# A change to a kernel

A Trainium2 kernel in raw Bass. Each change is traced through the code before it is run; then its result is given, and at the end why.

## The inputs

From the reference program:

~~~python
kernel_name = 'mk_macaron_d2_jaxref_r8_c3f962'
~~~

The reference program's inputs, by name, type and shape:

~~~text
L0_attn_x: float32 [16, 256, 128]
L0_attn_norm1_w: float32 [128]
L0_attn_Wx: float32 [128, 128]
L0_attn_Wy: float32 [128, 128]
L0_attn_conv_w: float32 [4, 128]
L0_attn_conv_b: float32 [128]
L0_attn_Wi: float32 [128, 128]
L0_attn_Wa: float32 [128, 128]
L0_attn_lam: float32 [128]
L0_attn_Wo: float32 [128, 128]
L0_attn_norm2_w: float32 [128]
L0_attn_Wg: float32 [128, 512]
L0_attn_Wu: float32 [128, 512]
L0_attn_Wd: float32 [512, 128]
L0_ffn_weight_q: int8 [128, 128]
L0_ffn_weight_scale: float32 [128]
L0_ffn_bias: float32 [128]
L1_attn_Wq: float32 [128, 128]
L1_attn_bq: float32 [128]
L1_attn_Wk: float32 [128, 128]
L1_attn_bk: float32 [128]
L1_attn_Wv: float32 [128, 128]
L1_attn_bv: float32 [128]
L1_attn_Wg: float32 [128, 128]
L1_attn_bg: float32 [128]
L1_attn_Wo: float32 [128, 128]
L1_attn_bo: float32 [128]
L1_ffn_Wg_s: float32 [256, 128]
L1_ffn_Wu_s: float32 [256, 128]
L1_ffn_Wd_s: float32 [128, 256]
L1_ffn_Wg: float32 [8, 256, 128]
L1_ffn_Wu: float32 [8, 256, 128]
L1_ffn_Wd: float32 [8, 128, 256]
L1_ffn_Wr: float32 [8, 128]
L1_ffn_rb: float32 [8]
~~~

## The kernel

This version passes the check below. Parts that the changes do not touch are left out, as marked.

~~~python
from contextlib import ExitStack
import concourse.bass as bass
from concourse import mybir
ALU = mybir.AluOpType
ACT = mybir.ActivationFunctionType
AX = mybir.AxisListType
ENG = mybir.EngineType
F32 = mybir.dt.float32
BF16 = mybir.dt.bfloat16
I32 = mybir.dt.int32
U8 = mybir.dt.uint8
P = 128
B, S, D = 16, 256, 128
TOKENS = B * S
GROUP = 512
TILES = GROUP // P
UNITS = TOKENS // GROUP
PAIRS = UNITS // 2
# ... lines 19 to 46 left out
R_WS, R_QB, R_BV, R_BO, R_RB = 0, P, 2 * P, 3 * P, 4 * P
NROWS = 4 * P + E_ROUTED
# ... lines 49 to 52 left out
def macaron_kernel(nc, x_in, wq64, cols_in, rows_in, l0_sq, l0_gu, l0_dn, l1_sq, moe_gu, moe_dn, moe_r,
                   consts_in, masks_in, rows_by_expert, rows_done, out):
    with ExitStack() as ctx:
# ... lines 56 to 59 left out
        def sem(name):
            return ctx.enter_context(nc.semaphore(name))
# ... lines 62 to 65 left out
        rows = sb("rows", [P, NROWS])
# ... lines 67 to 83 left out
        result_rows = consts[:, K_TOKEN:K_AWAY].rearrange("p (r u t) -> p r u t", r=TOP_K, u=UNITS)
        half_qb = sb("half_qb", [P, P])
# ... lines 86 to 90 left out
        def ln_set(name):
            return {k: sb(f"{name}_{k}", [P, UNITS, TILES] + ([6] if k == "stats" else []))
                    for k in ("stats", "msum", "mdif", "m2", "mean", "var", "ve", "rstd", "shift")}
        lq, lf, lr, lg = ln_set("lq"), ln_set("lf"), ln_set("lr"), ln_set("lg")
        xmax = sb("xmax", [P, UNITS, TILES])
        xmin = sb("xmin", [P, UNITS, TILES])
        amax = sb("amax", [P, UNITS, TILES])
        qs = sb("qs", [P, UNITS, TILES])
        qinv = sb("qinv", [P, UNITS, TILES])
        qscale = sb("qscale", [P, UNITS, TILES])
# ... lines 101 to 103 left out
        ms = sb("ms", [P, UNITS, TILES])
        r1 = sb("r1", [P, UNITS, TILES])
        r2 = sb("r2", [P, UNITS, TILES])
        ss = sb("ss", [P, UNITS, TILES])
# ... lines 108 to 132 left out
        first2 = two("first2", [P, TOP_K, TILES, E_ROUTED])
        slot = two("slot", [P, TILES, E_ROUTED])
        slotf = two("slotf", [P, TOP_K, TILES, E_ROUTED])
        scoref = two("scoref", [P, TOP_K, TILES, E_ROUTED])
        sidx = two("sidx", [P, TOP_K * TILES], I32)
        carry = two("carry", [P, E_ALL])
        egate = two("egate", [P, GROUP])
        ehid = two("ehid", [P, IJ, GROUP])
        taken = sb("taken", [P, E_ALL])
        cnt = sb("cnt", [P, E_ROUTED])
        tl = sb("tl", [P, 2, E_ROUTED])
        ready = sb("ready", [P, E_ROUTED])
        avail = sb("avail", [P, E_ROUTED])
        cum = sb("cum", [P, E_ROUTED])
        step = sb("step", [P, E_ROUTED])
        skip = sb("skip", [P, E_ROUTED])
        unused = sb("unused", [P, LAST_WAVE])
        cmp = sb("cmp", [P, WIDEST, E_ROUTED])
        cmpt = sb("cmpt", [P, WIDEST, E_ROUTED])
        etabf = sb("etabf", [P, LAST_WAVE])
        stab = sb("stab", [P, WIDEST])
        rtabf = sb("rtabf", [P, LAST_WAVE])
        beyond = sb("beyond", [P, LAST_WAVE])
        first_end = sb("first_end", [P, 1])
        etab = two("etab", [P, NT], I32)
        rtab = two("rtab", [P, NT], I32)
        away_of = sb("away_of", [P, LAST_WAVE], I32)
        tin = [sb(f"tin{k}", [P, ROW]) for k in range(RING)]
        tin_dst = [tin[k][:, :].bitcast(I32)[:, ROW_DST:ROW_DST + 1] for k in range(RING)]
        tdst = sb("tdst", [P, RING], I32)
        tout = sb("tout", [P, RING, P])
        twt = [sb(f"twt{k}", [P, 2, INNER]) for k in range(WRING)]
        tint = [sb(f"tint{k}", [P, P]) for k in range(TURNS)]
        tsil = [sb(f"tsil{k}", [P, INNER]) for k in range(TURNS)]
        thidt = [sb(f"thidt{k}", [P, IJ, P]) for k in range(TURNS)]
        gxt = [xc[h][:, :, :].rearrange("p b s -> p (b s)") for h in range(2)]
        at = two("at", [P, GROUP])
        across = two("across", [P, SEQS, P])
        tseg = two("tseg", [P, GROUP])
        tseg2 = two("tseg2", [P, GROUP // 2])
        got = [hid[k // 2][:, 2 * (k % 2):2 * (k % 2) + 2, :] for k in range(4)]
        bank = [ctx.enter_context(nc.psum_tensor(f"bank{i}", [P, GROUP], F32)) for i in range(8)]
        FB_BANK, M_BANK, Q_BANK, R_BANK, E_BANK = 2, 3, 5, 6, 7
        s_first = sem("s_first"); s_xin = {i: sem(f"s_xin{i}") for i in range(1, PAIRS - 1)}
        s_load = sem("s_load"); s_load2 = sem("s_load2"); s_act_const = sem("s_act_const")
        s_const = sem("s_const"); s_pool_const = sem("s_pool_const"); s_zfill = sem("s_zfill")
        s_cw = sem("s_cw"); s_dv = sem("s_dv"); s_pl = sem("s_pl"); s_ac = sem("s_ac")
        s_qve = sem("s_qve"); s_qroot = sem("s_qroot"); s_qmul = sem("s_qmul"); s_qi = sem("s_qi"); s_qtr = sem("s_qtr")
        s_qit = sem("s_qit"); s_qy = sem("s_qy"); s_qxb = sem("s_qxb"); s_xq = sem("s_xq")
        s_fve = sem("s_fve"); s_fr1 = sem("s_fr1"); s_frstd = sem("s_frstd"); s_t = sem("s_t"); s_ttr = sem("s_ttr")
        s_tx = sem("s_tx"); s_xb = sem("s_xb"); s_conv = sem("s_conv"); s_y = sem("s_y"); s_yb = sem("s_yb")
        s_ga = sem("s_ga"); s_sa = sem("s_sa"); s_gi = sem("s_gi"); s_si = sem("s_si"); s_a = sem("s_a"); s_a2 = sem("s_a2")
        s_om = sem("s_om"); s_sq = sem("s_sq"); s_ix = sem("s_ix"); s_b = sem("s_b"); s_scan = sem("s_scan"); s_hy = sem("s_hy")
        s_mix = sem("s_mix"); s_fxn = sem("s_fxn"); s_h1 = sem("s_h1"); s_ss = sem("s_ss"); s_s2 = sem("s_s2"); s_xh = sem("s_xh")
        s_u = sem("s_u"); s_utr = sem("s_utr"); s_ut = sem("s_ut")
        s_fg = sem("s_fg"); s_gelu = sem("s_gelu"); s_fu = sem("s_fu"); s_hid = sem("s_hid"); s_ffn = sem("s_ffn"); s_xl = sem("s_xl")
        s_rve = sem("s_rve"); s_rroot = sem("s_rroot"); s_rxn = sem("s_rxn"); s_rtr = sem("s_rtr"); s_rxt = sem("s_rxt")
        s_rl = sem("s_rl"); s_rlb = sem("s_rlb"); s_pr = sem("s_pr"); s_first2 = sem("s_first2"); s_pref = sem("s_pref")
        s_slot = sem("s_slot"); s_idx = sem("s_idx"); s_rows = sem("s_rows"); s_carry = sem("s_carry"); s_table = sem("s_table")
        s_scat = [sem(f"s_scat{h}") for h in range(2)]
        s_sg = sem("s_sg"); s_silu = sem("s_silu"); s_su = sem("s_su"); s_sh = sem("s_sh"); s_sd = sem("s_sd"); s_xsh = sem("s_xsh")
        s_in = [sem(f"s_in{k}") for k in range(RING)]
        s_st = [sem(f"s_st{k}") for k in range(RING)]
        s_wt = [sem(f"s_wt{k}") for k in range(WRING)]
        s_tt = sem("s_tt"); s_ttc = sem("s_ttc"); s_tgu = sem("s_tgu"); s_tsil = sem("s_tsil")
        s_thid = sem("s_thid"); s_tdn = sem("s_tdn"); s_tyc = sem("s_tyc"); s_tdst = sem("s_tdst")
        s_got = [sem(f"s_got{u}") for u in range(UNITS)]; s_add = sem("s_add")
        s_gve = sem("s_gve"); s_groot = sem("s_groot"); s_gxn = sem("s_gxn"); s_gtr = sem("s_gtr"); s_gx = sem("s_gx")
        s_gk = sem("s_gk"); s_gks = sem("s_gks"); s_gg = sem("s_gg"); s_ggs = sem("s_ggs"); s_gq = sem("s_gq")
        s_gqs = sem("s_gqs"); s_gv = sem("s_gv"); s_vb = sem("s_vb")
        s_q0 = sem("s_q0"); s_dg = sem("s_dg"); s_lvl = [sem(f"s_lvl{h}") for h in range(2)]
        s_upd = [sem(f"s_upd{h}") for h in range(2)]; s_pred = [sem(f"s_pred{h}") for h in range(2)]
        s_cross = sem("s_cross"); s_cc = sem("s_cc"); s_o = sem("s_o"); s_oc = sem("s_oc"); s_op = sem("s_op")
        s_xbo = sem("s_xbo"); s_x = sem("s_x"); s_out = sem("s_out")
        FIRST, LOADS = 5, 6
        SCAT = 16 * TOP_K * TILES
        ZERO_ROWS, ZERO_PARTS = 11, REGION // (11 * P)
        ZERO_FILLS = ZERO_PARTS * E_ROUTED + 1
        counted = {"dve": 0, "pool": 0, "act": 0}
        def dve_step(dve, ins):
            counted["dve"] += 1
            ins.then_inc(s_dv, 1)
            dve.wait_ge(s_dv, counted["dve"])
        def pool_step(pool, ins):
            counted["pool"] += 1
            ins.then_inc(s_pl, 1)
            pool.wait_ge(s_pl, counted["pool"])
        def act_step(act, ins):
            counted["act"] += 1
            ins.then_inc(s_ac, 1)
            act.wait_ge(s_ac, counted["act"])
        def xu(u):
            return x[:, u // 2, u % 2, :]
        def xg(u):
            return xu(u).rearrange("p (t d) -> p t d", t=TILES)
        def tiled(ap):
            return ap.rearrange("p (t d) -> p t d", t=TILES)
        def seqs(ap):
            return ap.rearrange("p (b s) -> p b s", b=SEQS)
        def n(u, p=0):
            return UNITS * p + (u + 1)
        def pair(i, p=0):
            return PAIRS * p + (i + 1)
        def tile_mm(pe, ps, lhs, rhs, w=P):
            for t in range(TILES):
                m = pe.matmul(ps[:, t * w:(t + 1) * w], lhs[:, t * P:(t + 1) * P], rhs, start=True, stop=True)
            return m
        def transposes(pe, ps, src, idn):
            for t in range(TILES):
                m = pe.transpose(ps[:, t * P:(t + 1) * P], src[:, t, 0:P], idn)
            return m
        def ln_stats(dve, ln, u):
            for t in range(TILES):
                m = dve.bn_stats(ln["stats"][:, u, t, :], xg(u)[:, t, :])
            counted["dve"] += 1
            m.then_inc(s_dv, 1)
        def ln_moments(dve, ln, i, counter):
            of = slice(2 * i, 2 * i + 2)
            stats = ln["stats"]
            dve.wait_ge(s_dv, counted["dve"])
            dve.tensor_tensor(ln["msum"][:, of, :], stats[:, of, :, 1], stats[:, of, :, 4], ALU.add)
            dve.tensor_tensor(ln["mdif"][:, of, :], stats[:, of, :, 1], stats[:, of, :, 4], ALU.subtract)
# ... lines 255 to 269 left out
                                               neg_half[:, :].rearrange("p (u t) -> p u t", u=2), ALU.mult))
            return pool.tensor_tensor(ln["shift"][:, of, :], ln["shift"][:, of, :], scale[:, of, :], ALU.mult)
        def ln_apply_scalar(act, ln, u, scale, dst):
            for t in range(TILES):
                m = act.activation(dst[:, t, 0:D], xg(u)[:, t, :], ACT.Identity, scale=scale[:, u, t:t + 1],
                                   bias=ln["shift"][:, u, t:t + 1])
            return m
        def q_ready(dve, u, p):
            if p:
                dve.wait_ge(s_xl, n(u))
            elif u // 2 == PAIRS - 1:
                dve.wait_ge(s_load, 16 * LOADS)
            elif u >= 2:
                dve.wait_ge(s_xin[u // 2], 16)
        def q_stats_vector(dve, u, p):
            q_ready(dve, u, p)
            ln_stats(dve, lq, u)
        def q_limits_vector(dve, u, p):
            q_ready(dve, u, p)
            dve.tensor_reduce(xmax[:, u, :], xg(u), AX.X, ALU.max)
            m = dve.tensor_reduce(xmin[:, u, :], xg(u), AX.X, ALU.min)
            counted["dve"] += 1
            m.then_inc(s_dv, 1)
        def q_mom_vector(dve, i, p):
            of = slice(2 * i, 2 * i + 2)
            ln_moments(dve, lq, i, s_qve)
            dve.tensor_tensor(xmax[:, of, :], xmax[:, of, :], lq["mean"][:, of, :], ALU.subtract)
            dve_step(dve, dve.tensor_tensor(xmin[:, of, :], lq["mean"][:, of, :], xmin[:, of, :], ALU.subtract))
            dve_step(dve, dve.tensor_tensor(amax[:, of, :], xmax[:, of, :], xmin[:, of, :], ALU.max))
        def q_root_gpsimd(pool, i, p):
            pool.wait_ge(s_qve, pair(i, p))
            ln_root(pool, lq, i).then_inc(s_qroot, 1)
        def q_par_vector(dve, i, p):
            of = slice(2 * i, 2 * i + 2)
            dve.wait_ge(s_qroot, pair(i, p))
            dve_step(dve, dve.tensor_tensor(amax[:, of, :], amax[:, of, :], lq["rstd"][:, of, :], ALU.mult))
            dve_step(dve, dve.tensor_scalar(qs[:, of, :], amax[:, of, :], Q_EPS, 1.0 / 127.0, ALU.max, ALU.mult))
            dve_step(dve, dve.reciprocal(qinv[:, of, :], qs[:, of, :]))
            dve_step(dve, dve.tensor_tensor(qscale[:, of, :], qinv[:, of, :], lq["rstd"][:, of, :], ALU.mult))
        def q_scale_vector(dve, u, p):
            for t in range(TILES):
                m = dve.tensor_scalar(qt[u % 2][:, t, :], xg(u)[:, t, :], lq["mean"][:, u, t:t + 1],
                                      qscale[:, u, t:t + 1], ALU.subtract, ALU.mult)
            m.then_inc(s_qmul, 1)
        def q_bias_gpsimd(pool, u, p):
# ... lines 315 to 321 stand in the diff
            if n(u, p) > 2:
                dve.wait_ge(s_qtr, n(u, p) - 2)
            dve.tensor_scalar(qi[h][:, :, :], qt[h][:, :, :], MAGIC, -MAGIC, ALU.add, ALU.add).then_inc(s_qi, 1)
        def q_turn_tensor(pe, u, p):
            pe.wait_ge(s_qi, n(u, p))
            if n(u, p) > 1:
                pe.wait_ge(s_xq, n(u, p) - 1)
            transposes(pe, bank[Q_BANK][:, 0:GROUP // 2].bitcast(BF16), qi[u % 2], ident_bf[:, :]).then_inc(s_qtr, 1)
        def q_copy_scalar(act, u, p):
            act.wait_ge(s_qtr, n(u, p))
            if n(u, p) > 2:
                act.wait_ge(s_qy, n(u, p) - 2)
            act.activation(qit[u % 2][:, :], bank[Q_BANK][:, 0:GROUP // 2].bitcast(BF16), ACT.Copy).then_inc(s_qit, 1)
        def q_mul_tensor(pe, u, p):
            pe.wait_ge(s_qit, n(u, p))
# ... lines 337 to 343 stand in the diff
            m.then_inc(s_xq, 1)
        def f_stats_vector(dve, u):
            dve.wait_ge(s_xq, n(u))
            ln_stats(dve, lf, u)
        def f_mom_vector(dve, i):
            of = slice(2 * i, 2 * i + 2)
            ln_moments(dve, lf, i, s_fve)
            dve.tensor_scalar(ms[:, of, :], lf["var"][:, of, :], 1.0 + RMS_EPS, RMS_EPS * LN_EPS, ALU.mult, ALU.add).then_inc(s_fve, 1)
        def f_root_gpsimd(pool, i):
            of = slice(2 * i, 2 * i + 2)
            pool.wait_ge(s_fve, 2 * pair(i))
            pool_step(pool, to_power(pool, r1[:, of, :], ms[:, of, :]))
            ln_shift(pool, lf, i, r1).then_inc(s_fr1, 1)
        def f_rstd_gpsimd(pool, i):
            pool.wait_ge(s_fve, 2 * pair(i))
            ln_root(pool, lf, i).then_inc(s_frstd, 1)
        def f_norm_scalar(act, u):
            act.wait_ge(s_fr1, pair(u // 2))
            if u >= 2:
                act.wait_ge(s_ttr, n(u) - 2)
            ln_apply_scalar(act, lf, u, r1, tt[u % 2]).then_inc(s_t, 1)
        def f_turn_tensor(pe, u):
            pe.wait_ge(s_t, n(u))
            if u >= 2:
                pe.wait_ge(s_si, n(u) - 2)
            transposes(pe, bank[u % 2], tt[u % 2], ident).then_inc(s_ttr, 1)
        def f_tx_scalar(act, u):
            act.wait_ge(s_ttr, n(u))
            if u >= 2:
                act.wait_ge(s_y, n(u) - 2)
            act.activation(xp[u % 2][:, :, PAD:], seqs(bank[u % 2][:, :]), ACT.Copy).then_inc(s_tx, 1)
        def f_xb_tensor(pe, u):
            if u == 0:
                pe.wait_ge(s_const, 2)
            pe.wait_ge(s_tx, n(u))
            for k in range(TAPS):
                m = pe.matmul(bank[u % 2][:, :], w_conv[:, k, :], xp[u % 2][:, :, k:k + S], start=(k == 0), stop=(k == PAD))
            m.then_inc(s_xb, 1)
        def f_xc_scalar(act, u):
            act.wait_ge(s_xb, n(u))
            if u >= 2:
                act.wait_ge(s_ix, n(u) - 2)
            act.activation(xc[u % 2][:, :, :], seqs(bank[u % 2][:, :]), ACT.Identity, bias=cols[:, CB:CB + 1]).then_inc(s_conv, 1)
        def f_y_tensor(pe, u):
            pe.wait_ge(s_conv, n(u))
# ... lines 389 to 431 left out
        def f_b_gpsimd(pool, u):
            h = u % 2
            pool.wait_ge(s_sq, n(u))
            pool.wait_ge(s_ix, n(u))
            pool.tensor_tensor(bufB[h][:, :], bufD[h][:, :], bufB[h][:, :], ALU.mult).then_inc(s_b, 1)
# ... lines 437 to 455 left out
        def f_apply_vector(dve, u):
# ... lines 457 to 460 left out
            for t in range(TILES):
                m = dve.tensor_scalar(h1[u % 2][:, t, :], xg(u)[:, t, :], lf["mean"][:, u, t:t + 1], lf["rstd"][:, u, t:t + 1],
# ... lines 463 to 481 left out
        def f_xh_gpsimd(pool, u):
            pool.wait_ge(s_h1, n(u))
            pool.tensor_tensor(xg(u), xg(u), h1[u % 2][:, :, :], ALU.add).then_inc(s_xh, 1)
# ... lines 485 to 536 left out
        def r_stats_vector(dve, u, p):
            if p:
                dve.wait_ge(s_x, n(u))
            else:
                dve.wait_ge(s_xq, n(u, 1))
# ... lines 542 to 566 left out
        def r_bias_vector(dve, u, p):
            dve.wait_ge(s_rl, n(u, p))
            dve.tensor_tensor(probs[u % 2][:, :, :],
                              bank[R_BANK][:, 0:TILES * E_ROUTED].rearrange("p (t e) -> p t e", t=TILES),
                              rows[:, None, R_RB:R_RB + E_ROUTED].to_broadcast([P, TILES, E_ROUTED]),
# ... lines 572 to 575 left out
        def r_rank_vector(dve, u, p):
# ... lines 577 to 580 left out
            pj = probs[h][:, :, None, :].to_broadcast(every)
            pe_ = probs[h][:, :, :, None].to_broadcast(every)
            dve.tensor_tensor(above[h][:, :, :, :], pj, pe_, ALU.is_gt)
            dve_step(dve, dve.tensor_tensor(equal[h][:, :, :, :], pj, pe_, ALU.is_equal))
            dve_step(dve, dve.tensor_tensor(equal[h][:, :, :, :], equal[h][:, :, :, :],
                                            lower[:, None, :, :].to_broadcast(every), ALU.mult))
# ... lines 587 to 604 left out
        def r_slot_vector(dve, u, p):
# ... lines 606 to 610 left out
            dve.tensor_tensor(slot[h][:, :, :], pref[:, 0:TILES, :],
                              carry[h][:, None, 0:E_ROUTED].to_broadcast([P, TILES, E_ROUTED]), ALU.add)
# ... lines 613 to 618 left out
            dve_step(dve, dve.tensor_tensor(slotf[h][:, :, :, :], first2[h][:, :, :, :],
                                            slot[h][:, None, :, :].to_broadcast([P, TOP_K, TILES, E_ROUTED]), ALU.mult))
# ... lines 621 to 628 left out
        def r_scatter_gpsimd(pool, u, p, r):
# ... lines 630 to 634 left out
            pool.sem_inc(s_carry, 1)
# ... lines 636 to 639 left out
        def table_vector(dve, p, w):
# ... lines 641 to 643 left out
            def over_e(a):
                return a[:, None, :].to_broadcast([P, wide, E_ROUTED])
            if w == 0:
                dve_step(dve, dve.memset(taken[:, :], 0.0))
            dve.wait_ge(s_slot, WAVE_UNITS[w] + 1 + (UNITS + 1) * p)
# ... lines 649 to 658 left out
            dve_step(dve, dve.tensor_tensor(cmp[:, 0:wide, :],
                                            consts[:, K_J128:K_J128 + wide, None].to_broadcast([P, wide, E_ROUTED]),
# ... lines 661 to 674 left out
        def away_vector(dve, p):
# ... lines 676 to 684 left out
            dve_step(dve, dve.tensor_tensor(cmpt[:, 0:wide, :], cmp[:, 0:wide, :],
                                            step[:, None, :].to_broadcast([P, wide, E_ROUTED]), ALU.mult))
# ... lines 687 to 772 left out
        def x_tensor(pe, p, s):
            b = IO_BANKS[p][s]
            before = last_with(IO_BANKS[p], s)
            if before is None:
                if p == 0:
                    pe.wait_ge(s_si, UNITS)
                    pe.wait_ge(s_ut, UNITS)
                else:
                    pe.wait_ge(s_tyc, NT)
                    if s:
                        pe.wait_ge(s_x, UNITS)
# ... lines 784 to 803 left out
            if s >= LAG_UP and s - LAG_UP < NT:
# ... lines 805 to 809 left out
                elif p == 0 and j:
                    pe.wait_ge(s_xl, UNITS)
# ... lines 812 to 854 left out
        def t_store_gpsimd(pool, p, j):
            g = p * NT + j
            pool.wait_ge(s_tyc, g + 1)
            dst = tin_dst[g % RING]
            if j >= TAIL:
                pool.wait_ge(s_tdst, (NT - TAIL) * p + j - TAIL + 1)
                dst = tdst[:, g % RING:g % RING + 1]
            pool.sem_inc(s_carry, 1)
            pool.indirect_dma_start(out=rows_done, out_offset=bass.IndirectOffsetOnAxis(ap=dst, axis=0),
                                    in_=tout[:, g % RING, :], in_offset=None).then_inc(s_st[g % RING], 16)
        def t_stored_sync(sp_, p):
            for k in range(RING):
                sp_.wait_ge(s_st[k], 16 * len(range(k, NT * (p + 1), RING)))
        late = [[bufA[0], bufB[0]], [bufA[1], bufB[1]], [bufC[0], bufD[0]], [bufC[1], bufD[1]]]
        def c_place(u, p, r):
            return late[u % 4][r][:, :] if p and u >= 4 else got[u % 4][:, r, :]
        def c_fetch_sync(sp_, u, p):
            if p == 0 and u >= 4:
                sp_.wait_ge(s_add, n(u, p) - 4)
            for r in range(TOP_K):
                src = rows_done[(r * UNITS + u) * GROUP:(r * UNITS + u + 1) * GROUP, :].rearrange("(t p) d -> p t d", p=P)
                sp_.dma_start(tiled(c_place(u, p, r)), src).then_inc(s_got[u], 16)
        def c_add_vector(dve, u, p):
            dve.wait_ge(s_xsh, n(u, p))
            dve.wait_ge(s_got[u], 16 * TOP_K * (p + 1))
            dve_step(dve, dve.tensor_tensor(xu(u), xu(u), c_place(u, p, 0), ALU.add))
            dve.tensor_tensor(xu(u), xu(u), c_place(u, p, 1), ALU.add).then_inc(s_add, 1)
        COPIES = LEVELS + 1
        def halves(ap, w):
            return ap.rearrange("p (b two r) -> p b two r", two=2, r=w)
        def gb(u, k):
            return bank[2 * (u % 2) + k]
        def g_stats_vector(dve, u):
            dve.wait_ge(s_add, n(u))
            ln_stats(dve, lg, u)
        def g_mom_vector(dve, i):
            ln_moments(dve, lg, i, s_gve)
        def g_root_gpsimd(pool, i):
            pool.wait_ge(s_gve, pair(i))
            pool_step(pool, ln_root(pool, lg, i))
            ln_shift(pool, lg, i, lg["rstd"]).then_inc(s_groot, 1)
        def g_apply_scalar(act, u):
            act.wait_ge(s_groot, pair(u // 2))
            if u >= 2:
                act.wait_ge(s_gtr, n(u) - 2)
# ... lines 900 to 906 stand in the diff
                pe.wait_ge(s_tyc, NT)
            pe.wait_ge(s_gxn, n(u))
            if u >= 2:
                pe.wait_ge(s_oc, n(u) - 2)
            transposes(pe, gb(u, 0), tt[u % 2], ident).then_inc(s_gtr, 1)
        def g_copy_scalar(act, u):
            act.wait_ge(s_gtr, n(u))
            if u >= 2:
                act.wait_ge(s_gv, n(u) - 2)
                act.wait_ge(s_gg, n(u) - 2)
            act.activation(gxt[u % 2], gb(u, 0)[:, :], ACT.Copy).then_inc(s_gx, 1)
        def g_query_tensor(pe, u):
            pe.wait_ge(s_gx, n(u))
            if u >= 2:
                pe.wait_ge(s_x, n(u) - 2)
            pe.matmul(gb(u, 1)[:, :], a_sq[:, 0, :], gxt[u % 2], start=True, stop=True).then_inc(s_gq, 1)
        def g_key_tensor(pe, u):
            pe.wait_ge(s_gx, n(u))
            pe.matmul(gb(u, 0)[:, :], a_sq[:, 1, :], gxt[u % 2], start=True, stop=True).then_inc(s_gk, 1)
        def g_query_scalar(act, u):
            act.wait_ge(s_gq, n(u))
            if u >= 2:
                act.wait_ge(s_dg, n(u) - 2)
                act.wait_ge(s_q0, n(u) - 2)
            act.activation(bufD[u % 2][:, :], gb(u, 1)[:, :], ACT.Identity, bias=cols[:, BQ:BQ + 1]).then_inc(s_gqs, 1)
        def g_key_scalar(act, u):
            h = u % 2
            act.wait_ge(s_gk, n(u))
            if u >= 2:
                act.wait_ge(s_cross, n(u) - 2)
            act_step(act, act.activation(bufB[h][:, :], gb(u, 0)[:, :], ACT.Tanh, scale=0.5, bias=half_cols[:, BK:BK + 1]))
            act.activation(bufB[h][:, :], bufB[h][:, :], ACT.Copy, scale=0.5, bias=0.5).then_inc(s_gks, 1)
        def g_gate_tensor(pe, u):
            pe.wait_ge(s_gqs, n(u))
            pe.matmul(gb(u, 1)[:, :], a_sq[:, 3, :], gxt[u % 2], start=True, stop=True).then_inc(s_gg, 1)
        def g_value_tensor(pe, u):
            pe.wait_ge(s_gks, n(u))
            for t in range(TILES):
                m = pe.matmul(gb(u, 0)[:, t * P:(t + 1) * P], gxt[u % 2][:, t * P:(t + 1) * P], a_sq[:, 2, :],
                              start=True, stop=True)
            m.then_inc(s_gv, 1)
        def g_gate_scalar(act, u):
            h = u % 2
            act.wait_ge(s_gg, n(u))
            if u >= 2:
# ... lines 952 to 954 left out
        def g_value_vector(dve, u):
# ... lines 956 to 958 left out
            dve.tensor_tensor(tiled(bufC[u % 2][:, :]), tiled(gb(u, 0)[:, :]),
                              rows[:, None, R_BV:R_BV + P].to_broadcast([P, TILES, P]), ALU.add).then_inc(s_vb, 1)
# ... lines 961 to 987 left out
        def g_level_vector(dve, u, lv):
# ... lines 989 to 1000 left out
            dve.tensor_tensor(halves(bufA[h][:, :], w)[:, :, 1, :], halves(bufA[h][:, :], w)[:, :, 1, :],
                              seg[:, :, 0:1].to_broadcast([P, nb, w]), ALU.mult)
            m = dve.tensor_tensor(halves(bufB[h][:, :], w)[:, :, 0, :], halves(bufB[h][:, :], w)[:, :, 0, :],
                                  seg[:, :, 1:2].to_broadcast([P, nb, w]), ALU.mult)
# ... lines 1005 to 1007 left out
            if lv == 0:
                m = dve.copy_predicated(at[h][:, :], masks[:, (LEVELS - 1) * 256:], gb(u, 1)[:, :])
            else:
                m = dve.copy_predicated(halves(at[h][:, :], w // 2)[:, :, 1, :],
                                        masks[:, (lv - 1) * 256:lv * 256].rearrange("p (b r) -> p b r", r=w // 2),
                                        halves(gb(u, (lv - 1) % 2)[:, :], w // 2)[:, :, 1, :])
            m.then_inc(s_pred[h], 1)
        def g_last_vector(dve, u):
            h, k = u % 2, u // 2
            dve.wait_ge(s_pred[h], COPIES * k + LEVELS)
            dve.tensor_copy(halves(at[h][:, :], P // 2)[0:P // 2, :, 1, :],
                            halves(gb(u, (LEVELS - 1) % 2)[0:P // 2, :], P // 2)[:, :, 1, :]
                            ).then_inc(s_pred[h], 1)
        def g_cross_tensor(pe, u):
            h, k = u % 2, u // 2
            pe.wait_ge(s_upd[h], LEVELS * (k + 1))
            pe.wait_ge(s_pred[h], COPIES * k + LEVELS)
            for b in range(SEQS):
                m = pe.matmul(gb(u, 1)[:, b * P:(b + 1) * P], bufB[h][:, 2 * b * P:(2 * b + 1) * P],
                              bufA[h][:, (2 * b + 1) * P:(2 * b + 2) * P], start=True, stop=True)
            m.then_inc(s_cross, 1)
        def g_cross_scalar(act, u):
            act.wait_ge(s_cross, n(u))
            if u >= 2:
                act.wait_ge(s_o, n(u) - 2)
            act.activation(across[u % 2][:, :, :], gb(u, 1)[:, 0:SEQS * P].rearrange("p (b c) -> p b c", b=SEQS),
                           ACT.Copy).then_inc(s_cc, 1)
        def g_read_tensor(pe, u):
            h, k = u % 2, u // 2
            pe.wait_ge(s_cc, n(u))
            pe.wait_ge(s_pred[h], COPIES * (k + 1))
            v = bufC[h]
            for b in range(SEQS):
                c0, c1 = 2 * b * P, (2 * b + 1) * P
                pe.matmul(gb(u, 0)[:, c0:c0 + P], v[:, c0:c0 + P], at[h][:, c0:c0 + P], start=True, stop=True)
                pe.matmul(gb(u, 0)[:, c1:c1 + P], v[:, c0:c0 + P], across[h][:, b, :], start=True, stop=False)
                m = pe.matmul(gb(u, 0)[:, c1:c1 + P], v[:, c1:c1 + P], at[h][:, c1:c1 + P], start=False, stop=True)
            m.then_inc(s_o, 1)
        def g_read_scalar(act, u):
            act.wait_ge(s_o, n(u))
            if u >= 2:
                act.wait_ge(s_op, n(u) - 2)
            act.activation(bufE[u % 2][:, :], gb(u, 0)[:, :], ACT.Copy).then_inc(s_oc, 1)
        def g_out_tensor(pe, u):
            pe.wait_ge(s_oc, n(u))
# ... lines 1053 to 1059 stand in the diff
            sp_.dma_start(out[:, u // 2, u % 2, :], xu(u)).then_inc(s_out, 16)
        def k_first_vector(dve):
            dve.scalar_tensor_tensor(out=wq[:, :], in0=wq_int[:, :, 0], scalar=0.5, in1=rows[:, R_WS:R_WS + P],
                                     op0=ALU.mult, op1=ALU.mult)
            dve.tensor_copy(ident_bf[:, :], ident)
            dve.tensor_scalar(half_qb[:, :], rows[:, R_QB:R_QB + P], 0.5, None, ALU.mult)
            dve.tensor_copy(before_bf[:, :], consts[:, K_BEFORE:K_BEFORE + P])
            dve.memset(ones, 1.0)
            for k in range(TAPS):
                m = dve.tensor_scalar(cw_diag[:, k, :], ident, cols[:, CW0 + k:CW0 + k + 1], None, ALU.mult)
            m.then_inc(s_const, 1)
        def k_taps_tensor(pe):
            pe.wait_ge(s_const, 1)
            pe.matmul(bank[E_BANK][:, :], ones, cw_diag.rearrange("p k d -> p (k d)"), start=True, stop=True).then_inc(s_cw, 1)
        def k_weights_vector(dve):
            dve.wait_ge(s_load, 16 * LOADS)
            dve_step(dve, dve.tensor_scalar(w_sq[:, 0:2, :], w_sq[:, 0:2, :], cols[:, N1W:N1W + 1], None, ALU.mult))
            dve.wait_ge(s_cw, 1)
            dve.tensor_tensor(w_conv[:, :, :], w_sq[:, 0:1, :].to_broadcast([P, TAPS, P]),
                              bank[E_BANK][:, :].rearrange("p (k d) -> p k d", k=TAPS), ALU.mult)
            dve.tensor_scalar(half_cols[:, :], cols[:, :], 0.5, None, ALU.mult)
            dve.tensor_copy(masks[:, :], masks_wide)
            dve.tensor_scalar(w_gu[:, :, :], w_gu[:, :, :], cols[:, N2W:N2W + 1], None, ALU.mult).then_inc(s_const, 1)
        def k_decay_vector(dve):
            dve.wait_ge(s_act_const, 1)
            dve_step(dve, dve.tensor_scalar(sp[:, 3:4], cols[:, LAM:LAM + 1], 0.0, sp[:, 2:3], ALU.max, ALU.add))
            dve.tensor_scalar(decay[:, :], sp[:, 3:4], -0.5 * C_CONST, None, ALU.mult).then_inc(s_const, 1)
        def k_decay_scalar(act):
            act_step(act, act.activation(sp[:, 0:1], cols[:, LAM:LAM + 1], ACT.Abs))
            act_step(act, act.activation(sp[:, 1:2], sp[:, 0:1], ACT.Exp, scale=-1.0))
            act.activation(sp[:, 2:3], sp[:, 1:2], ACT.Ln, bias=1.0).then_inc(s_act_const, 1)
        def k_loads_sync(sp_):
            sp_.dma_start(x[:, 0, :, :], x_in[:, 0, :, :]).then_inc(s_first, 16)
            sp_.dma_start(cols[:, :], cols_in).then_inc(s_first, 16)
            sp_.dma_start(rows[:, :], rows_in).then_inc(s_first, 16)
            sp_.dma_start(consts[:, :], consts_in).then_inc(s_first, 16)
            sp_.dma_start(wq_int, wq64.bitcast(I32).rearrange("p (n w) -> p n w", w=2)).then_inc(s_first, 16)
            for i in range(1, PAIRS):
                sp_.dma_start(x[:, i, :, :], x_in[:, i, :, :]).then_inc(s_xin.get(i, s_load), 16)
            sp_.dma_start(w_sq[:, :, :], l0_sq).then_inc(s_load, 16)
            sp_.dma_start(w_gu[:, :, :], l0_gu).then_inc(s_load, 16)
            sp_.dma_start(masks_wide, masks_in).then_inc(s_load, 16)
            sp_.dma_start(w_dn[:, :, :], l0_dn).then_inc(s_load, 16)
            sp_.dma_start(w_r[:, :], moe_r).then_inc(s_load, 16)
            sp_.dma_start(a_sq[:, :, :], l1_sq).then_inc(s_load2, 16)
# ... lines 1105 to 1127 left out
        def _(sp_):
# ... lines 1129 to 1403 left out
            sp_.wait_ge(s_out, 16 * UNITS)
# ... lines 1405 to 1934 left out
            r_slot_vector(dve, 7, 1)
            x_vector(dve, 1, 39)
            table_vector(dve, 1, 4)
            x_vector(dve, 1, 40)
            away_vector(dve, 1)
            e_add_vector(dve, 6, 1)
            x_vector(dve, 1, 41)
            e_hid_vector(dve, 7, 1, 0)
            for s in range(42, 44):
                x_vector(dve, 1, s)
            e_hid_vector(dve, 7, 1, 1)
            for s in range(44, 46):
                x_vector(dve, 1, s)
            e_add_vector(dve, 7, 1)
            for s in range(46, 77):
                x_vector(dve, 1, s)
            c_add_vector(dve, 0, 1)
            c_add_vector(dve, 1, 1)
            c_add_vector(dve, 2, 1)
            c_add_vector(dve, 3, 1)
            c_add_vector(dve, 4, 1)
            c_add_vector(dve, 5, 1)
            c_add_vector(dve, 6, 1)
            c_add_vector(dve, 7, 1)
        @block.gpsimd
        def _(pool):
            k_first_gpsimd(pool)
            q_root_gpsimd(pool, 0, 0)
            q_bias_gpsimd(pool, 0, 0)
            q_bias_gpsimd(pool, 1, 0)
            f_root_gpsimd(pool, 0)
            f_rstd_gpsimd(pool, 0)
            q_root_gpsimd(pool, 1, 0)
            q_bias_gpsimd(pool, 2, 0)
            q_bias_gpsimd(pool, 3, 0)
            q_root_gpsimd(pool, 2, 0)
            f_b_gpsimd(pool, 0)
            f_root_gpsimd(pool, 1)
            f_rstd_gpsimd(pool, 1)
            f_b_gpsimd(pool, 1)
            f_xh_gpsimd(pool, 0)
            q_bias_gpsimd(pool, 4, 0)
            f_root2_gpsimd(pool, 0)
            q_bias_gpsimd(pool, 5, 0)
            q_root_gpsimd(pool, 3, 0)
            f_xh_gpsimd(pool, 1)
            f_root2_gpsimd(pool, 1)
            q_bias_gpsimd(pool, 6, 0)
            q_bias_gpsimd(pool, 7, 0)
            f_b_gpsimd(pool, 2)
            f_xh_gpsimd(pool, 2)
            f_root2_gpsimd(pool, 2)
            f_root_gpsimd(pool, 2)
            f_rstd_gpsimd(pool, 2)
            f_b_gpsimd(pool, 3)
            q_root_gpsimd(pool, 0, 1)
            q_bias_gpsimd(pool, 0, 1)
            f_xh_gpsimd(pool, 3)
            f_root2_gpsimd(pool, 3)
            q_bias_gpsimd(pool, 1, 1)
            f_root_gpsimd(pool, 3)
            f_rstd_gpsimd(pool, 3)
            f_b_gpsimd(pool, 4)
            r_root_gpsimd(pool, 0, 0)
            f_xh_gpsimd(pool, 4)
            f_root2_gpsimd(pool, 4)
            f_b_gpsimd(pool, 5)
            q_root_gpsimd(pool, 1, 1)
            r_scatter_gpsimd(pool, 0, 0, 0)
            f_root2_gpsimd(pool, 5)
            q_bias_gpsimd(pool, 2, 1)
            r_scatter_gpsimd(pool, 0, 0, 1)
            f_b_gpsimd(pool, 6)
            q_bias_gpsimd(pool, 3, 1)
            f_xh_gpsimd(pool, 5)
            f_xh_gpsimd(pool, 6)
            r_scatter_gpsimd(pool, 1, 0, 0)
            f_root2_gpsimd(pool, 6)
            r_scatter_gpsimd(pool, 1, 0, 1)
            f_b_gpsimd(pool, 7)
            r_root_gpsimd(pool, 1, 0)
            f_xh_gpsimd(pool, 7)
            f_root2_gpsimd(pool, 7)
            q_root_gpsimd(pool, 2, 1)
            r_scatter_gpsimd(pool, 2, 0, 0)
            q_bias_gpsimd(pool, 4, 1)
            q_bias_gpsimd(pool, 5, 1)
            r_scatter_gpsimd(pool, 2, 0, 1)
            r_scatter_gpsimd(pool, 3, 0, 0)
            r_scatter_gpsimd(pool, 3, 0, 1)
            r_root_gpsimd(pool, 2, 0)
            for j in range(0, 4):
                t_store_gpsimd(pool, 0, j)
            r_scatter_gpsimd(pool, 4, 0, 0)
            t_store_gpsimd(pool, 0, 4)
            q_root_gpsimd(pool, 3, 1)
            for j in range(5, 8):
                t_store_gpsimd(pool, 0, j)
            r_scatter_gpsimd(pool, 4, 0, 1)
            t_store_gpsimd(pool, 0, 8)
            q_bias_gpsimd(pool, 6, 1)
            r_scatter_gpsimd(pool, 5, 0, 0)
            for j in range(9, 11):
                t_store_gpsimd(pool, 0, j)
            q_bias_gpsimd(pool, 7, 1)
            t_store_gpsimd(pool, 0, 11)
            r_scatter_gpsimd(pool, 5, 0, 1)
            for j in range(12, 15):
                t_store_gpsimd(pool, 0, j)
            r_root_gpsimd(pool, 3, 0)
            for j in range(15, 26):
                t_store_gpsimd(pool, 0, j)
            r_scatter_gpsimd(pool, 6, 0, 0)
            for j in range(26, 28):
                t_store_gpsimd(pool, 0, j)
            r_scatter_gpsimd(pool, 6, 0, 1)
            for j in range(28, 34):
                t_store_gpsimd(pool, 0, j)
            r_scatter_gpsimd(pool, 7, 0, 0)
            for j in range(34, 36):
                t_store_gpsimd(pool, 0, j)
            r_scatter_gpsimd(pool, 7, 0, 1)
            for j in range(36, 71):
                t_store_gpsimd(pool, 0, j)
            g_root_gpsimd(pool, 0)
            g_bias_gpsimd(pool, 0)
            g_root_gpsimd(pool, 1)
            g_bias_gpsimd(pool, 1)
            g_root_gpsimd(pool, 2)
            g_bias_gpsimd(pool, 2)
            g_bias_gpsimd(pool, 3)
            r_root_gpsimd(pool, 0, 1)
            g_bias_gpsimd(pool, 4)
            g_root_gpsimd(pool, 3)
            g_bias_gpsimd(pool, 5)
            r_scatter_gpsimd(pool, 0, 1, 0)
            r_scatter_gpsimd(pool, 0, 1, 1)
            r_scatter_gpsimd(pool, 1, 1, 0)
            r_scatter_gpsimd(pool, 1, 1, 1)
            r_root_gpsimd(pool, 1, 1)
            g_bias_gpsimd(pool, 6)
            g_bias_gpsimd(pool, 7)
            r_scatter_gpsimd(pool, 2, 1, 0)
            r_scatter_gpsimd(pool, 2, 1, 1)
            r_scatter_gpsimd(pool, 3, 1, 0)
            r_scatter_gpsimd(pool, 3, 1, 1)
            for j in range(0, 8):
                t_store_gpsimd(pool, 1, j)
            r_root_gpsimd(pool, 2, 1)
            for j in range(8, 12):
                t_store_gpsimd(pool, 1, j)
            r_scatter_gpsimd(pool, 4, 1, 0)
            t_store_gpsimd(pool, 1, 12)
            r_scatter_gpsimd(pool, 4, 1, 1)
            for j in range(13, 15):
                t_store_gpsimd(pool, 1, j)
            r_scatter_gpsimd(pool, 5, 1, 0)
            r_scatter_gpsimd(pool, 5, 1, 1)
            for j in range(15, 27):
                t_store_gpsimd(pool, 1, j)
            r_root_gpsimd(pool, 3, 1)
            for j in range(27, 31):
                t_store_gpsimd(pool, 1, j)
            r_scatter_gpsimd(pool, 6, 1, 0)
            r_scatter_gpsimd(pool, 6, 1, 1)
            for j in range(31, 34):
                t_store_gpsimd(pool, 1, j)
            r_scatter_gpsimd(pool, 7, 1, 0)
            t_store_gpsimd(pool, 1, 34)
            r_scatter_gpsimd(pool, 7, 1, 1)
            for j in range(35, 71):
                t_store_gpsimd(pool, 1, j)
        @block.tensor
        def _(pe):
            k_taps_tensor(pe)
            q_turn_tensor(pe, 0, 0)
            q_mul_tensor(pe, 0, 0)
            q_turn_tensor(pe, 1, 0)
            q_mul_tensor(pe, 1, 0)
            f_turn_tensor(pe, 0)
            f_turn_tensor(pe, 1)
            f_xb_tensor(pe, 0)
            q_turn_tensor(pe, 2, 0)
            f_y_tensor(pe, 0)
            q_mul_tensor(pe, 2, 0)
            f_xb_tensor(pe, 1)
            f_ga_tensor(pe, 0)
            q_turn_tensor(pe, 3, 0)
            f_y_tensor(pe, 1)
            f_gi_tensor(pe, 0)
            q_mul_tensor(pe, 3, 0)
            f_ga_tensor(pe, 1)
            f_gi_tensor(pe, 1)
            f_mix_tensor(pe, 0)
            f_turn_tensor(pe, 2)
            q_turn_tensor(pe, 4, 0)
# ... lines 2131 to 3052 left out
~~~

## The check

Each version is built for the chip and then run in the instruction-level simulator with its race detector on. The run must end, and the outputs must be finite and agree with the reference within bounds. A version can fail by a data race, a semaphore race, a deadlock, NaN or inf, wrong values, a read of memory that it has not written, or a refusal by the build. The simulator fills memory that was never written with NaN and refuses most reads of bytes that still belong to an earlier tile.

## Change 1, to the kernel above

~~~diff
--- before.py
+++ after.py
@@ -315,7 +315,8 @@
             if n(u, p) == 1:
                 pool.wait_ge(s_const, 1)
             pool.wait_ge(s_qmul, n(u, p))
-            pool.tensor_tensor(xg(u), xg(u), half_qb[:, None, :].to_broadcast([P, TILES, P]), ALU.add).then_inc(s_qxb, 1)
+            pool.sem_inc(s_carry, 1)
+            pool.dma_start(xg(u), half_qb[:, None, :].to_broadcast([P, TILES, P]), accum_op=ALU.add).then_inc(s_qxb, 16)
         def q_whole_vector(dve, u, p):
             h = u % 2
             dve.wait_ge(s_qmul, n(u, p))
@@ -337,7 +338,7 @@
             tile_mm(pe, bank[Q_BANK], qit[u % 2], wq[:, :]).then_inc(s_qy, 1)
         def q_out_vector(dve, u, p):
             dve.wait_ge(s_qy, n(u, p))
-            dve.wait_ge(s_qxb, n(u, p))
+            dve.wait_ge(s_qxb, 16 * n(u, p))
             for t in range(TILES):
                 m = dve.scalar_tensor_tensor(out=xg(u)[:, t, :], in0=bank[Q_BANK][:, t * P:(t + 1) * P],
                                              scalar=qs[:, u, t:t + 1], in1=xg(u)[:, t, :], op0=ALU.mult, op1=ALU.add)
@@ -900,7 +901,8 @@
             ln_apply_scalar(act, lg, u, lg["rstd"], tt[u % 2]).then_inc(s_gxn, 1)
         def g_bias_gpsimd(pool, u):
             pool.wait_ge(s_gxn, n(u))
-            pool.tensor_tensor(xg(u), xg(u), rows[:, None, R_BO:R_BO + P].to_broadcast([P, TILES, P]), ALU.add).then_inc(s_xbo, 1)
+            pool.sem_inc(s_carry, 1)
+            pool.dma_start(xg(u), rows[:, None, R_BO:R_BO + P].to_broadcast([P, TILES, P]), accum_op=ALU.add).then_inc(s_xbo, 16)
         def g_turn_tensor(pe, u):
             if u == 0:
                 pe.wait_ge(s_thid, NT)
@@ -1053,7 +1055,7 @@
             tile_mm(pe, gb(u, 1), bufE[u % 2], a_sq[:, 4, :]).then_inc(s_op, 1)
         def g_add_vector(dve, u):
             dve.wait_ge(s_op, n(u))
-            dve.wait_ge(s_xbo, n(u))
+            dve.wait_ge(s_xbo, 16 * n(u))
             dve.tensor_tensor(xu(u), xu(u), gb(u, 1)[:, :], ALU.add).then_inc(s_x, 1)
         def o_store_sync(sp_, u):
             sp_.wait_ge(s_add, n(u, 1))
~~~

### Trace

1. Hunks in order.
   - Hunk 1, `q_bias_gpsimd`: the Pool `tensor_tensor` add becomes `pool.sem_inc(s_carry, 1)` plus an accumulating DMA from broadcast `half_qb` into `xg(u)`, with `s_qxb` raised by 16.
   - Hunk 2, `q_out_vector`: the wait becomes `16 * n(u, p)` on `s_qxb`.
   - Hunk 3, `g_bias_gpsimd`: the same exchange, from `rows[:, R_BO:R_BO+P]` into `xg(u)`, on `s_xbo`.
   - Hunk 4, `g_add_vector`: the wait becomes `16 * n(u)` on `s_xbo`.

2. Operand legality. The destination is `[P, 4, 128]` fp32 in SBUF, each element named once. The source is `[P, 4, 128]` with a repeated middle dim. The Trainium skill's DMA page lets a source repeat and ties accumulate during DMA to GpSimd issue. No PSUM and no cast are involved, and dim 0 is the partition on both sides. Legal.

3. Who wrote the sources? `half_qb` is written in `k_first_vector` before `m.then_inc(s_const, 1)`, and `pool.wait_ge(s_const, 1)` stands before the first Pool use. `rows` arrives under `s_first`; the wait for it is not printed, but `rows` is used far earlier through `R_WS` by the vector engine, whose results feed this chain. Settled.

4. Does the DMA race with earlier readers of `xg(u)`? `q_scale_vector` reads it and raises `s_qmul`; Pool waits `s_qmul >= n(u, p)` before issue. For g, `ln_apply_scalar` reads it and raises `s_gxn`, which Pool waits for. Those waits stay, so the issue side is ordered.

5. Does `s_carry` break a waiter? `r_scatter_gpsimd` and `t_store_gpsimd` already raise it by 1 before their indirect DMAs. Any wait on it is in lines left out, so nothing is concluded here.

6. Totals: `s_qxb` gets 16 for each of 8 units in 2 passes, 256 in all; the last wait is 16 * 16 = 256. `s_xbo` gets 128; the last wait is 16 * 8 = 128. No hang from the counts.

7. Does reaching 16 * n(u) mean that DMA u has landed? Before, each add raised the semaphore once on completion on one engine. Now each DMA posts sixteen +1 writes from engines that finish independently, and every unit shares one semaphore. The DMA page says that with two in flight, the later one's early increments can fill the earlier one's count. So the question is whether two can be in flight together.

8. Take g units 2 and 3. Pool prints `g_bias_gpsimd(pool, 2)` then `g_bias_gpsimd(pool, 3)` with nothing between them. The second waits only for `s_gxn >= 4`; it has no wait on `s_xbo` or `s_x`. `g_add_vector(2)` waits for `s_op >= 3` and `s_xbo >= 48`.

9. Is DMA 3 held until `g_add_vector(2)` has passed by some other path? `s_gxn` 4 needs `s_groot >= 2` and `s_gtr >= 2`. The first is also needed by `g_apply_scalar(2)`, so it precedes `g_add_vector(2)`. The second is the transposes of unit 1, which wait for `s_gxn >= 2` and not for `s_x`. `g_query_tensor(4)` does wait for `s_x >= 3`, but it follows `s_gx` 5 and hence `g_apply_scalar(4)`, after unit 3. The printed waits give no edge from `g_add_vector(2)` to DMA 3. The full ACT order is not printed, yet none of the printed ACT helpers up to unit 3 waits on `s_x`.

10. So DMAs 2 and 3 can both be in flight. With 32 from units 0 and 1, `s_xbo` can reach 48 by, say, 12 increments of DMA 2 and 4 of DMA 3. `g_add_vector(2)` may then add into `xg(2)` while the accumulate still reads or writes some of its partitions.

11. The q side: `q_bias_gpsimd(pool, 0, 0)` and `(1, 0)` are adjacent too, as are units 2, 3 and 6, 7 of pass 0. The second is gated by `s_qmul`, raised by the vector engine; whether `q_scale_vector(1)` stands before `q_out_vector(0)` is in lines left out. If it does, the same mixing occurs there, earlier in the run. Elsewhere, `s_st` is one per ring slot, and `s_got[u]` waits for the full total of its DMAs, so those avoid the mixing.

12. Weighing. Operands are legal, counts add up, and issue is ordered after the readers. The fault is a shared DMA semaphore with intermediate thresholds: a wait that increments of different DMAs can meet. The unordered access to `xg(u)` and any wrong sums follow from that wait, so the semaphore race should be reported first.

Verdict before the run: it fails with a semaphore race (chance of passing: 14 in 100).

### Result

The version failed with a semaphore race.

~~~text
SemaphoreRace: DVE (I-2642) waits for semaphore $120 s_qxb >= 16, which can be met by Pool (I-5830) (incremented it to 16) and also by Pool (I-5833) (incremented it to 32): on hardware the wait may pass after either.
~~~

## Trying a fix

Step 11 found it: DVE's `s_qxb >= 16` should count the first bias DMA (Pool I-5830), but the second (I-5833, reaching 32) is not ordered behind it. Waiting on Pool for all earlier increments orders them without new semaphores; `s_xbo`, steps 8 to 10, needs the same.

~~~diff
--- before.py
+++ after.py
@@ -316,4 +316,6 @@
                 pool.wait_ge(s_const, 1)
             pool.wait_ge(s_qmul, n(u, p))
+            if n(u, p) > 1:
+                pool.wait_ge(s_qxb, 16 * (n(u, p) - 1))
             pool.sem_inc(s_carry, 1)
             pool.dma_start(xg(u), half_qb[:, None, :].to_broadcast([P, TILES, P]), accum_op=ALU.add).then_inc(s_qxb, 16)
@@ -902,4 +904,6 @@
         def g_bias_gpsimd(pool, u):
             pool.wait_ge(s_gxn, n(u))
+            if u:
+                pool.wait_ge(s_xbo, 16 * u)
             pool.sem_inc(s_carry, 1)
             pool.dma_start(xg(u), rows[:, None, R_BO:R_BO + P].to_broadcast([P, TILES, P]), accum_op=ALU.add).then_inc(s_xbo, 16)
~~~

Each new DMA is issued only after all earlier increments on its semaphore, so its own increments follow those that any earlier DVE wait counts. The new waits need only DMAs already issued, so they add no cycle, and no semaphore is added. The remaining risk is in left-out lines: a waiter on `s_carry`, or another reader of `x` that relied on Pool's order. That risk looks modest. Chance of passing: 83 in 100.

The patched version passed the check.

The run confirms that the patched version passes in the simulator; it was not run on a chip. The patch cures the fault. It gives up the overlap of consecutive bias DMAs: Pool also holds its later work until the previous one has landed. The `s_xbo` wait mends the second printed place, but no run tested it alone. That `s_carry` has no waiter that the added increments upset was a guess at left-out lines; the pass fits it.

## Why change 1 failed

The deciding rule is on the Trainium skill's DMA page: each participating engine posts its own +1, so when two DMAs in flight share a semaphore, 16 need not mean that the first has landed. Before the change each Pool add raised the count by 1, once, on its own completion, and Pool's queue is in order, so no count could be made up of parts of two adds.

The outputs could be wrong on a chip: the page reports stale partitions on trn2 from this pattern, and DVE could read and rewrite `xg(0)` while the accumulate is unfinished.

The trace in hindsight. Step 7 decided it. The pair in the message is on the q side, which step 11 named but left conditional because the vector order of `q_scale_vector(1)` and `q_out_vector(0)` was not printed. The result settles that doubt: the pair was not ordered.

The g-side case of steps 8 to 10 would be the same fault on `s_xbo`. The message does not mention it; the patched version orders it too. Step 9 also leaned on an ACT order not printed, and step 11's "those avoid the mixing" for `s_st` rests on ring guards left out. Step 11 is wrong that `s_got[u]` always waits for the full total: the wait of pass 0 is for `16 * TOP_K`, half of what the semaphore reaches in pass 1. That wait is safe only if the fetches of pass 1 are ordered after it or after the increments that it counts, and the lines that order them are left out.

The totals of 256 and 128, the wait of 48, and `s_x >= 3` for `g_query_tensor(4)` recount correctly.

To carry over. When an engine add becomes a DMA, look for a wait that counts one DMA on a semaphore but not a later one. The later DMA must not be issued before the DMAs that the wait counts have fully landed or the wait has passed. A wait that counts both DMAs in full needs no order between their increments. Multiplying the thresholds by 16 does not supply that order.
